# Pacing of the row gathers on the gpsimd queue in the first layer

A Trainium2 kernel in raw Bass, reviewed for correctness before it was run.

## The reference

~~~python
import numpy as np
import jax
import jax.numpy as jnp
def _softmax(x, axis=-1):
    return jax.nn.softmax(x, axis=axis)
def _gelu(x):
    return jax.nn.gelu(x, approximate=True)
def _silu(x):
    return jax.nn.silu(x)
def _sigmoid(x):
    return jax.nn.sigmoid(x)
def _layernorm(x, axis=-1, eps=1e-05):
    m = jnp.mean(x, axis=axis, keepdims=True)
    v = jnp.var(x, axis=axis, keepdims=True)
    return (x - m) / jnp.sqrt(v + eps)
def _scatter_add(tgt, idx, src, axis=0):
    return tgt.at[idx].add(src)
def _segment_sum(src, seg, n):
    return jax.ops.segment_sum(src, seg, n)
kernel_name = 'mk_gnn_resnorm_d2_gnn_r32_2d070c'
def setup_inputs(seed: int=0):
    np.random.seed(seed)
    _w = jnp.asarray
    def _rec_inputs():
        import jax
        import jax.numpy as jnp
        _gk = jax.random.key(seed)
        x = -0.0005121 + 1.001 * jax.random.normal(jax.random.fold_in(_gk, 1), (3125, 64), jnp.float32)
        _s = jax.random.randint(jax.random.fold_in(_gk, 2), (25000,), 0, 3125, jnp.int32)
        _d = jax.random.randint(jax.random.fold_in(_gk, 3), (25000,), 0, 3125, jnp.int32)
        _loop = jnp.arange(3125, dtype=jnp.int32)
        src = jnp.concatenate([_s, _d, _loop])
        dst = jnp.concatenate([_d, _s, _loop])
        _o = jnp.argsort(dst, stable=True)
        src = src[_o]
        dst = dst[_o]
        edge_attr_3 = jax.random.uniform(jax.random.fold_in(_gk, 12), (53125, 3), jnp.float32, 0.0, 0.999999)
        edge_attr_64 = -8.16379e-05 + 0.999858 * jax.random.normal(jax.random.fold_in(_gk, 13), (53125, 64), jnp.float32)
        return (x, src, dst, edge_attr_3, edge_attr_64)
    x, src, dst, edge_attr_3, edge_attr_64 = _rec_inputs()
    def _L0_gnn_setup():
        import jax, jax.numpy as jnp
        import numpy as np
        N, E = (50000, 25000)
        C_IN, C_OUT, DIM, K = (64, 64, 3, 2)
        EPS = 1e-05
        def _spline_basis(edge_attr):
            D = edge_attr.shape[1]
            v = edge_attr * (K - 1)
            k0 = jnp.floor(v)
            frac = v - k0
            k0 = k0.astype(jnp.int32)
            bits = np.stack(np.unravel_index(np.arange(2 ** D), (2,) * D), axis=-1).astype(np.int32)
            bits_f = jnp.asarray(bits, dtype=edge_attr.dtype)
            w = jnp.where(bits_f[None] > 0, frac[:, None, :], 1.0 - frac[:, None, :])
            weights = jnp.prod(w, axis=-1)
            idx_d = jnp.clip(k0[:, None, :] + bits[None], 0, K - 1)
            radix = jnp.asarray(K ** np.arange(D), dtype=jnp.int32)
            idx = jnp.sum(idx_d * radix, axis=-1)
            return (weights, idx)
        key = jax.random.key(seed)
        k1, k2, k3, k4, k5 = jax.random.split(key, 5)
        x = jax.random.normal(k1, (N, C_IN), dtype=jnp.float32)
        edge_index = jax.random.randint(k2, (2, E), 0, N, dtype=jnp.int32)
        edge_attr = jax.random.uniform(k3, (E, DIM), dtype=jnp.float32)
        W = jax.random.normal(k4, (K ** DIM, C_IN, C_OUT), dtype=jnp.float32) * 0.05
        root = jax.random.normal(k5, (C_IN, C_OUT), dtype=jnp.float32) * 0.05
        gamma = jnp.ones((C_OUT,), dtype=jnp.float32)
        beta = jnp.zeros((C_OUT,), dtype=jnp.float32)
        return {'x': x, 'edge_attr': edge_attr, 'W': W, 'root': root, 'gamma': gamma, 'beta': beta, 'edge_index': edge_index}
    _L0_gnn_all = _L0_gnn_setup()
    _L0_gnn_in = {k: v for k, v in _L0_gnn_all.items() if k in ('W', 'root', 'gamma', 'beta')}
    del _L0_gnn_all
    def _L1_gnn_setup():
        import jax, jax.numpy as jnp
        import numpy as np
        N_NODES = 3125
        N_EDGES = 50000
        EMB = 64
        BN_EPS = 1e-05
        key = jax.random.key(seed)
        ks = jax.random.split(key, 8)
        node_feats = jax.random.normal(ks[0], (N_NODES, EMB), dtype=jnp.float32)
        edge_feats = jax.random.normal(ks[1], (N_EDGES, EMB), dtype=jnp.float32)
        src = jax.random.randint(ks[2], (N_EDGES,), 0, N_NODES, dtype=jnp.int32)
        dst = jax.random.randint(ks[3], (N_EDGES,), 0, N_NODES, dtype=jnp.int32)
        lim1 = 1.0 / np.sqrt(EMB)
        lim2 = 1.0 / np.sqrt(2 * EMB)
        W1 = jax.random.uniform(ks[4], (EMB, 2 * EMB), minval=-lim1, maxval=lim1, dtype=jnp.float32)
        b1 = jax.random.uniform(ks[5], (2 * EMB,), minval=-lim1, maxval=lim1, dtype=jnp.float32)
        W2 = jax.random.uniform(ks[6], (2 * EMB, EMB), minval=-lim2, maxval=lim2, dtype=jnp.float32)
        b2 = jax.random.uniform(ks[7], (EMB,), minval=-lim2, maxval=lim2, dtype=jnp.float32)
        bn_gamma = jnp.ones((EMB,), dtype=jnp.float32)
        bn_beta = jnp.zeros((EMB,), dtype=jnp.float32)
        return {'node_feats': node_feats, 'edge_feats': edge_feats, 'src': src, 'dst': dst, 'W1': W1, 'b1': b1, 'W2': W2, 'b2': b2, 'bn_gamma': bn_gamma, 'bn_beta': bn_beta}
    _L1_gnn_all = _L1_gnn_setup()
    _L1_gnn_in = {k: v for k, v in _L1_gnn_all.items() if k in ('W1', 'b1', 'W2', 'b2', 'bn_gamma', 'bn_beta')}
    del _L1_gnn_all
    return {'x': x, 'src': src, 'dst': dst, 'edge_attr_3': edge_attr_3, 'edge_attr_64': edge_attr_64, 'L0_gnn_W': _L0_gnn_in['W'], 'L0_gnn_root': _L0_gnn_in['root'], 'L0_gnn_gamma': _L0_gnn_in['gamma'], 'L0_gnn_beta': _L0_gnn_in['beta'], 'L1_gnn_W1': _L1_gnn_in['W1'], 'L1_gnn_b1': _L1_gnn_in['b1'], 'L1_gnn_W2': _L1_gnn_in['W2'], 'L1_gnn_b2': _L1_gnn_in['b2'], 'L1_gnn_bn_gamma': _L1_gnn_in['bn_gamma'], 'L1_gnn_bn_beta': _L1_gnn_in['bn_beta']}
def reference(x, src, dst, edge_attr_3, edge_attr_64, L0_gnn_W, L0_gnn_root, L0_gnn_gamma, L0_gnn_beta, L1_gnn_W1, L1_gnn_b1, L1_gnn_W2, L1_gnn_b2, L1_gnn_bn_gamma, L1_gnn_bn_beta):
    import jax
    import jax.numpy as jnp
    def _L0_gnn_ref(x, edge_attr, W, root, gamma, beta, edge_index):
        import jax, jax.numpy as jnp
        import numpy as np
        N, E = (50000, 25000)
        C_IN, C_OUT, DIM, K = (64, 64, 3, 2)
        EPS = 1e-05
        def _spline_basis(edge_attr):
            D = edge_attr.shape[1]
            v = edge_attr * (K - 1)
            k0 = jnp.floor(v)
            frac = v - k0
            k0 = k0.astype(jnp.int32)
            bits = np.stack(np.unravel_index(np.arange(2 ** D), (2,) * D), axis=-1).astype(np.int32)
            bits_f = jnp.asarray(bits, dtype=edge_attr.dtype)
            w = jnp.where(bits_f[None] > 0, frac[:, None, :], 1.0 - frac[:, None, :])
            weights = jnp.prod(w, axis=-1)
            idx_d = jnp.clip(k0[:, None, :] + bits[None], 0, K - 1)
            radix = jnp.asarray(K ** np.arange(D), dtype=jnp.int32)
            idx = jnp.sum(idx_d * radix, axis=-1)
            return (weights, idx)
        src, dst = (edge_index[0], edge_index[1])
        Etot = edge_attr.shape[0]
        S = W.shape[0]
        weights, idx = _spline_basis(edge_attr)
        B = jnp.zeros((Etot, S), dtype=x.dtype).at[jnp.arange(Etot)[:, None], idx].add(weights)
        xj = x[src]
        z = (B[:, :, None] * xj[:, None, :]).reshape(Etot, S * x.shape[1])
        msg = z @ W.reshape(S * x.shape[1], W.shape[2])
        agg = jax.ops.segment_sum(msg, dst, num_segments=x.shape[0])
        cnt = jax.ops.segment_sum(jnp.ones((Etot,), dtype=x.dtype), dst, num_segments=x.shape[0])
        out = agg / jnp.maximum(cnt, 1.0)[:, None] + x @ root
        mean = jnp.mean(out, axis=0)
        var = jnp.var(out, axis=0)
        y = (out - mean) * jax.lax.rsqrt(var + EPS) * gamma + beta
        return jax.nn.elu(y)
    def _L1_gnn_ref(node_feats, edge_feats, src, dst, W1, b1, W2, b2, bn_gamma, bn_beta):
        import jax, jax.numpy as jnp
        import numpy as np
        N_NODES = 3125
        N_EDGES = 50000
        EMB = 64
        BN_EPS = 1e-05
        n_nodes = node_feats.shape[0]
        msg = node_feats[src] + edge_feats
        agg = jax.ops.segment_sum(msg, dst, num_segments=n_nodes)
        h = jax.nn.relu(agg @ W1 + b1) @ W2 + b2
        mean = jnp.mean(h, axis=0)
        var = jnp.mean(jnp.square(h - mean), axis=0)
        h = (h - mean) * jax.lax.rsqrt(var + BN_EPS) * bn_gamma + bn_beta
        return h
    edge_index = jnp.stack([src, dst])
    x = _layernorm(x + _L0_gnn_ref(x, edge_attr_3, L0_gnn_W, L0_gnn_root, L0_gnn_gamma, L0_gnn_beta, edge_index), axis=-1)
    x = _layernorm(x + _L1_gnn_ref(x, edge_attr_64, src, dst, L1_gnn_W1, L1_gnn_b1, L1_gnn_W2, L1_gnn_b2, L1_gnn_bn_gamma, L1_gnn_bn_beta), axis=-1)
    return x
_drawn_inputs = setup_inputs
def setup_inputs(seed=0):
    import zlib
    import numpy as np
    out = dict(_drawn_inputs(seed))
    spreads = {'L0_gnn_gamma': (1.0, 0.2),
     'L0_gnn_beta': (0.0, 0.1),
     'L1_gnn_bn_gamma': (1.0, 0.2),
     'L1_gnn_bn_beta': (0.0, 0.1)}
    factors = {'L1_gnn_b1': 3.927, 'L1_gnn_b2': 8.0}
    for name, (base, spread) in spreads.items():
        noise = np.random.default_rng([zlib.crc32(name.encode()), seed]).standard_normal(out[name].shape)
        drawn = base * np.exp(spread * noise) if base else spread * noise
        out[name] = jnp.asarray(drawn.astype(out[name].dtype))
    for name, factor in factors.items():
        out[name] = (out[name] * factor).astype(out[name].dtype)
    return out
~~~

## The kernel before

This version passed the check below.

Parts that the change does not touch are left out, as marked.

~~~python
import math
from contextlib import ExitStack
import concourse.bass as bass
from concourse import mybir
F32 = mybir.dt.float32
I32 = mybir.dt.int32
I16 = mybir.dt.int16
U8 = mybir.dt.uint8
F8 = mybir.dt.float8e4
BF16 = mybir.dt.bfloat16
ALU = mybir.AluOpType
ACT = mybir.ActivationFunctionType
AX = mybir.AxisListType
def gnn_two_layers(nc, x, src, dst, ea3, ea64, wk_d, root_d, gamma0, beta0,
                   w1_d, b1_d, w2_d, b2_d, gamma1, beta1, out):
    P = 128
    N, C = x.shape
    E = src.shape[0]
    NK = wk_d.shape[0]
    HID = w1_d.shape[1]
    D = ea3.shape[1]
    SLOTS = 4
    CH = 8
    T = -(-E // (P * CH * SLOTS)) * CH * SLOTS
    NCH = T // CH
    AHEAD = 2 * SLOTS
    STEP = 2
    IDXS = STEP * CH
    GATHERED = CH // 2 * 16
    WIN = 12
    KIN = NK + 1
    ZW = KIN * WIN
    RW = CH * WIN
    NR = -(-(N + WIN) // RW)
    NPAD = NR * RW
    PN = 125
    EVEN = PN // 16 * 16
    NT = N // PN
    TPB = 7
    NB = -(-NT // TPB)
    EARLY = (NB - 1) * TPB
    FINAL = 47
    NE = EARLY * PN
    NQ = -(-NT // 4)
    FULL = E // P
    REST = E - FULL * P
    BLK = -(-T // P)
    LASTROWS = FULL - (BLK - 1) * P
    TB = T - (BLK - 1) * P
    GROUP = 2
    GWIN = 20
    PAIRS = NT * GWIN
    G = T // GROUP
    GPC = CH // GROUP
    NA = -(-(N + GWIN) // 4) * 4
    MB = 2
    KEPT = 2 * MB
    TPA = 4
    AB = TPA * PN
    NAB = -(-N // AB)
    SPLIT = 3
    OVER_AT = 3
    WARM = 12
    TPP = 2 * TPA
    TAKEN = CH - 1
    TAKE_FROM, TAKE_TO = SLOTS - 1, NCH - 2 * SLOTS + 1
    TAKES = TAKE_TO - TAKE_FROM
    LEAD = 3
    assert (TAKE_TO - 1 - STEP) // STEP + 1 == (NCH - AHEAD) // STEP
    PARTS = 3
    HOTS = NT * P
    SHARP = 16384.0
    SHARES = {t: range(NT * (t - 1) // 6, NT * t // 6) for t in range(1, 7)}
    PIECES = (range(0, 7), range(7, 13), range(13, 19), range(19, NT))
    HIGH_BITS = -0x0F0F0F10
    COUNT_SCALE = 512.0
    NOWHERE = -8192.0
    MAGIC = 12582912.0
    EPS = 1e-5
    assert N == PN * NT and NB <= 4 and BLK == 4 and D == 3 and NK == 8 and NAB == 7 and NB * TPP >= NT > (NB - 1) * TPP
    assert NCH // STEP == NT + 1 and GPC == 4
    assert all(N - (T - (FINAL - 2 * (NB - 1 - b)) * CH) * (WIN - 1) >= b * TPB * PN for b in range(1, NB))
    assert N - (T - FINAL * CH) * (WIN - 1) >= NE and 0 < NT - EARLY <= TPB
    assert NCH % SLOTS == 0 and TAKE_TO <= NCH - SLOTS and TAKE_TO * CH * P <= E
    assert 0 <= LASTROWS < TB and P == 2 * C and HID == P and FULL == T - 1 and GPC % MB == 0
    ctx = ExitStack()
    with ctx:
        def sb(name, shape, dt=F32):
            return ctx.enter_context(nc.sbuf_tensor(name, shape, dt))
        def sem(name):
            return ctx.enter_context(nc.semaphore(name))
        adj = sb("adj", [P, NT, NA], U8)
        src_col = sb("src_col", [P, T], I32)
        idx = sb("idx", [P, AHEAD * CH], I32)
        dst_col = sb("dst_col", [P, T])
        rel = sb("rel", [P, T + STEP * CH])
        comb = sb("comb", [P, T + STEP * CH])
        srcp = sb("srcp", [P, T + STEP * CH])
        missed_row = sb("missed_row", [P, 1])
        missed_any = sb("missed_any", [1, 2], I32)
        base_f = sb("base_f", [1, T + 1])
        base = sb("base", [1, T], I32)
        turn = sb("turn", [1, G], I32)
        basis = sb("basis", [P, T + STEP * CH, KIN])
        place = adj[:, :, :].rearrange("p t w -> p (t w)").bitcast(F32)
        sizes = [BLK * P * D, BLK * P, BLK * P, D * T * 2, T * 4, T, T, T, T,
                 BLK * P, BLK * P]
        ends = [sum(sizes[:n + 1]) for n in range(len(sizes))]
        lead = NT * NA // 4 - ends[-1]
        (ea3_rows, src_rows_f, dst_rows_f, w_lohi, w_pair, in_group, srcf, srcj, group_steps,
         src_rows, dst_rows) = (
            place[:, lead + e - n:lead + e] for n, e in zip(sizes, ends))
        ea3_rows = ea3_rows.rearrange("p (b e d) -> p b e d", b=BLK, e=P)
        src_rows_f = src_rows_f.rearrange("p (b e) -> p b e", b=BLK)
        dst_rows_f = dst_rows_f.rearrange("p (b e) -> p b e", b=BLK)
        src_rows = src_rows.bitcast(I32).rearrange("p (b e) -> p b e", b=BLK)
        dst_rows = dst_rows.bitcast(I32).rearrange("p (b e) -> p b e", b=BLK)
        w_lohi = w_lohi.rearrange("p (d t s) -> p d t s", d=D, s=2)
        w_pair = w_pair.rearrange("p (t s) -> p t s", s=4)
        whot = sb("whot", [P, 2, CH, ZW])
        ohp = sb("ohp", [P, 2, CH, PN], BF16)
        pair = sb("pair", [P, 2, CH, PAIRS], BF16)
        rows = sb("rows", [P, SLOTS, CH, P])
        z_sb = sb("z_sb", [P, 2, CH, KIN, WIN])
        agg = sb("agg", [P, 2, NPAD])
        xs = sb("xs", [P, NT, PARTS * C], BF16)
        late = xs[:, :, :].rearrange("p t c -> p (t c)").bitcast(F32)
        x_nm = late[0:PN, 0:NT * C].rearrange("p (t c) -> p t c", c=C)
        LATE = NT * C
        early_sums = late[0:PN, LATE:LATE + 3 * C].rearrange("p (b c) -> p b c", c=C)
        w1 = late[:, LATE + 3 * C:LATE + 5 * C]
        w2 = late[:, LATE + 5 * C:LATE + 6 * C]
        vecs = late[0:PN, LATE + 6 * C:LATE + 8 * C].rearrange("p (n c) -> p n c", c=C)
        centring = late[:, LATE + 8 * C:LATE + 10 * C]
        scale = late[0:PN, LATE + 10 * C:LATE + 11 * C]
        std = late[0:PN, LATE + 11 * C:LATE + 12 * C]
        RAW_STEP = NA // 8 + 1
        x_raw, x_rest = (place[0:PN, (2 + n) * C:(2 + n) * C + NT * RAW_STEP].rearrange(
            "p (t s) -> p t s", s=RAW_STEP)[:, :, 0:C] for n in range(2))
        assert 3 * C + NT * RAW_STEP <= lead and 4 * (RAW_STEP + 4 * C) + 2 * NT <= N
        u = sb("u", [P, N])
        hid = rows[:, :, :, :].rearrange("p s t c -> p (s t c)")[:, 0:N]
        xroot = u[0:PN, 0:NT * C].rearrange("p (t c) -> p t c", c=C)
        xt = sb("xt", [C, PN])
        codes = [u[:, N - (2 - b) * (HOTS // 4):N - (1 - b) * (HOTS // 4)].bitcast(U8) for b in range(2)]
        hots = [u[0:PN, N - (2 - b) * (HOTS // 4):N - (1 - b) * (HOTS // 4)].bitcast(F8) for b in range(2)]
        made = z_sb[0:TAKES, :, :, :, :].rearrange("p b t k w -> p (b t k w)")
        src_taken = made[:, HOTS // 4:HOTS // 4 + P].bitcast(I32)
        made = made[:, 0:HOTS // 4].bitcast(U8)
        above = whot[0:TAKES, :, :, :].rearrange("p s t w -> p (s t w)")[:, 0:HOTS // 2].bitcast(I16)
        tile_starts = sb("tile_starts", [P, NT])
        top = sb("top", [P, 1])
        own = sb("own", [P, 1])
        own_i = sb("own_i", [P, 1], I32)
        CHECK_AT = N - HOTS // 2 - 3 * T
        CHECKED = CHECK_AT // C
        check = u[:, CHECK_AT:CHECK_AT + 3 * T].rearrange("p (n t) -> p n t", n=3)
        h_early = u[0:PN, NT * C + PN:NT * C + PN + EARLY * C].rearrange("p (t c) -> p t c", c=C)
# ... lines 159 to 205 left out
        x1_dram = nc.dram_tensor("x1_scratch", (N, C), F32).ap()
        codes_dram = nc.dram_tensor("codes_scratch", (TAKES, HOTS), U8).ap()
        ps = ctx.enter_context(nc.psum_tensor("ps", [P, 8, 512], F32))
# ... lines 209 to 220 left out
        ABOVE, CODES, XS_HI, XS_MID = 1, 2, 3, 4
# ... lines 222 to 227 left out
        SRC, DST = 1, 2
        turned = sem("turned")
        ends_ready, basis_in = sem("ends_ready"), sem("basis_in")
        SRC_COL, BASE_F, BASE, DST_COL = 1, 2, 3, 4
# ... lines 232 to 243 left out
        whot_used = sem("whot_used")
        z_done, zsb_ready = sem("z_done"), sem("zsb_ready")
        t_ready, added = sem("t_ready"), sem("added")
        m_ready = sem("m_ready")
# ... lines 248 to 314 left out
        JOIN = math.sqrt(nodes_by_half[0] * nodes_by_half[1]) / N
# ... lines 316 to 330 left out
        def _(sp):
# ... lines 332 to 349 left out
            sp.dma_start(b1[:, :], b1_d.rearrange("(p a) -> p a", a=1)).then_inc(weights_loaded, 16)
            for n, v in enumerate((b2_d, gamma1, beta1)):
                for half in range(2):
                    sp.dma_start(cols[C * half:C * (half + 1), n:n + 1], v.rearrange("(c a) -> c a", a=1)
                                 ).then_inc(cols_loaded, 16)
            def load_ea(c, s):
                sp.wait_ge(z_done, c * 2 + 2)
                sp.dma_start(rows[:, s, :, C:P], ea64_full[:, bass.ds(c * CH, CH), :]).then_inc(ea_loaded[s], 16)
            def load_x(n):
                sp.wait_ge(xt_turned, n)
                sp.sem_inc(begun, 1)
                sp.dma_start(x_now[:, :], x[bass.ds(n * PN, PN), :]).then_inc(x_copied, 16)
            def load_codes(c, par):
                sp.dma_start(codes[par], codes_dram[bass.ds(c - TAKE_FROM, 1), :].to_broadcast([P, HOTS])
                             ).then_inc(codes_loaded[par], 16)
            for s in range(SLOTS):
                load_ea(s, s)
            sp.wait_ge(codes_stored, 16)
            load_codes(TAKE_FROM, TAKE_FROM % 2)
            def load_chunk(i, s, taken_too=True):
                c = i * SLOTS + s
                load_ea(c, s)
                if s % STEP == 0:
                    load_x(i * (SLOTS // STEP) + (s // STEP - 1))
                if taken_too:
                    sp.wait_ge(taken, c - TAKE_FROM)
                    sp.sem_inc(begun, 1)
                    load_codes(c, s % 2)
            with sp.Fori(1, TAKE_TO // SLOTS) as i:
                for s in range(SLOTS):
                    load_chunk(i, s)
            for c in range(TAKE_TO // SLOTS * SLOTS, NCH - SLOTS):
                load_chunk(c // SLOTS, c % SLOTS, taken_too=(c < TAKE_TO))
            def load_counts(e, b):
                ts = bank_tiles(0, b)
                if b >= 2:
                    sp.wait_ge(early_folded[e], b - 1)
                sp.dma_start(cnt_rows[:, :], agg[0:1, 1, ts[0] * PN:(ts[-1] + 1) * PN].rearrange(
                    "o (t p) -> o t p", p=PN)).then_inc(counts_loaded[e], 16)
            sp.wait_ge(added, reached(1) * CH + 2 * CH)
            load_counts(0, 1)
            for s in range(SLOTS - 1):
                load_chunk(NCH // SLOTS - 1, s, taken_too=False)
                if s == 1:
                    sp.wait_ge(added, reached(2) * CH + 2 * CH)
                    load_counts(0, 2)
            sp.wait_ge(taken, TAKES + 1)
            sp.wait_ge(taken_kept, TAKES)
            for at in (slice(0, EVEN), slice(EVEN, PN)):
                sp.dma_start(x_nm[at], node_major(x)[at]).then_inc(late_loaded, 16)
            for low in (0, C):
                sp.dma_start(w1[low:low + C, :], w1_d).then_inc(late_loaded, 16)
            sp.dma_start(w2[:, :], w2_d).then_inc(late_loaded, 16)
            for n, v in enumerate((gamma0, beta0)):
                sp.dma_start(vecs[:, n, :], v.rearrange("(a c) -> a c", a=1).to_broadcast([PN, C])
                             ).then_inc(late_loaded, 16)
            sp.wait_ge(z_done, NCH * 2)
            sp.dma_start(rows[0:REST, SLOTS - 1, CH - 1, C:P], ea64[FULL * P:E, :]).then_inc(ea_rest_loaded, 16)
            sp.wait_ge(ea_rest_loaded, 16)
            sp.dma_start(rows[:, SLOTS - 1, 0:CH - 1, C:P], ea64_full[:, FULL - CH + 1:FULL, :]).then_inc(
                ea_loaded[SLOTS - 1], 16)
            sp.wait_ge(added, reached(3) * CH + 2 * CH)
            load_counts(0, 3)
            sp.wait_ge(flag_ready, 1)
            flag = sp.value_load(missed_any[0:1, 0:1], min_val=0, max_val=1 << 30)
            with sp.If(flag > 0):
                sp.wait_ge(agg_done, 1)
                with sp.Fori(0, FULL) as t:
                    sp.wait_ge(fb_added[0], t * NR + 1)
                    sp.dma_start(rows[:, 0, 0, C:P], ea64[bass.ds(t * P, P), :]).then_inc(fb_ea, 16)
                sp.wait_ge(fb_added[0], FULL * NR + 1)
                sp.dma_start(rows[0:REST, 0, 0, C:P], ea64[FULL * P:E, :]).then_inc(fb_ea, 16)
                sp.wait_ge(fb_added[0], T * NR + 1)
                for b in range(1, NB):
                    load_counts(1, b)
            for b in range(NB):
                sp.wait_ge(out_ready, b + 1)
                if len(bank_tiles(1, b)) > TPA:
                    sp.wait_ge(out_act_ready, b + 1)
                for at in (slice(0, EVEN), slice(EVEN, PN)):
                    sp.dma_start(tiles_of(node_major(out)[at], 1, b), tiles_of(res[at], 1, b)).then_inc(out_stored, 16)
            sp.wait_ge(out_stored, 32 * NB)
        @block.gpsimd
        def _(pool):
            nc.gpsimd.memset(ident[:, :], 0.0).then_inc(pool_step, 1)
            nc.gpsimd.iota(own_i[:, :], pattern=[[0, 1]], base=-PN, channel_multiplier=1).then_inc(iota_ready, 1)
            nc.gpsimd.iota(iota_i[:, :], pattern=[[1, PAIRS]], base=0, channel_multiplier=0).then_inc(iota_ready, 1)
            pool.wait_ge(pool_step, 1)
            nc.gpsimd.affine_select(out=ident[:, :], in_=ident[:, :], compare_op=ALU.not_equal, fill=1.0,
                                    base=0, pattern=[[-1, P]], channel_multiplier=1).then_inc(ident_ready, 1)
            def gather_chunk(r, n, in_step=True, last=False, one_taken=True):
                c, s = r * AHEAD + n, n % SLOTS
                if isinstance(r, int) and r == 0 and n < STEP:
                    pool.wait_ge(idx_loaded if n == 0 else idx_ready, 16 if n == 0 else 1)
                elif n % STEP == 0:
                    pool.wait_ge(idx_ready, r * (AHEAD // STEP) + (n // STEP + 1))
                pool.wait_ge(z_done, c * 2 + 2)
                for t in range(TAKEN if one_taken else CH):
                    if in_step and t % (CH // 2) == 0:
                        pool.wait_ge(zsb_ready, c * 2 + (t // (CH // 2) - LEAD))
                    if t == 0 or in_step and t % (CH // 2) == 0:
                        pool.sem_inc(begun, 1)
                    at = (n % AHEAD) * CH + t
                    pool.indirect_dma_start(
                        rows[:, s, t, 0:C], None, x,
                        bass.IndirectOffsetOnAxis(ap=idx[:, at:at + 1], axis=0)).then_inc(
                            gathered[0][0] if last and CH // 2 <= t < CH - STEP else gathered[s][t // (CH // 2)], 16)
            for c in range(SLOTS):
                gather_chunk(0, c, in_step=False, one_taken=(c >= TAKE_FROM))
            with nc.Fori(0, TAKE_TO // AHEAD, engines=[pool.engine], head_slot={pool.engine: 0}) as r:
                for n in range(AHEAD):
                    gather_chunk(r, SLOTS + n)
            for c in range(TAKE_TO // AHEAD * AHEAD + SLOTS, NCH):
                gather_chunk(c // AHEAD, c % AHEAD, last=(c == NCH - 1), one_taken=(c < TAKE_TO))
            def gather_again(of, layer):
                with pool.Fori(0, T) as t:
                    pool.wait_ge(fb_idx_ready[layer], t + 1)
                    pool.wait_ge(fb_added[layer], t * NR + 1)
                    pool.sem_inc(begun, 1)
                    pool.indirect_dma_start(
                        rows[:, 0, 0, 0:C], None, of,
                        bass.IndirectOffsetOnAxis(ap=fb_idx[:, 0:1], axis=0)).then_inc(fb_fetched[layer], 16)
            pool.wait_ge(flag_ready, 1)
            flag = pool.value_load(missed_any[0:1, 0:1], min_val=0, max_val=1 << 30)
            with pool.If(flag > 0):
                pool.wait_ge(agg_done, 1)
                gather_again(x, 0)
            pool.wait_ge(over_flag_ready, 1)
            flag1 = pool.value_load(missed_any[0:1, 1:2], min_val=0, max_val=1 << 30)
            with pool.If(flag1 > 0):
                pool.wait_ge(x1_stored, 16)
                gather_again(x1_dram, 1)
        @block.tensor
        def _(pe):
            pe.wait_ge(ident_ready, 1)
            def turn_rows(dstp, rows_of):
                for b in range(BLK):
                    n = P if b < BLK - 1 else TB
                    last = nc.tensor.transpose(dstp[:, b * P:b * P + n], rows_of(b)[0:n, :], ident[0:n, 0:n])
                last.then_inc(turned, 1)
            pe.wait_ge(ends_f_ready, SRC)
            turn_rows(ps[:, 4, :], lambda b: src_rows_f[:, b, :])
            pe.wait_ge(ends_f_ready, DST)
            turn_rows(ps[:, 5, :], lambda b: dst_rows_f[:, b, :])
            pe.wait_ge(ones_ready, 1)
            pe.wait_ge(ends_ready, SRC_COL)
            pe.wait_ge(ends_ready, BASE_F)
            nc.tensor.matmul(ps[:, 6, 0:T], ones[0:1, :], base_f[0:1, 0:T], start=True, stop=True)
            nc.tensor.matmul(ps[:, 4, 0:T], ones[0:1, :], base_f[0:1, 1:T + 1],
                             start=True, stop=True).then_inc(base_spread, 1)
            pe.wait_ge(ea3_loaded, 48)
            for d in range(D):
                turn_rows(ps[:, (0, 1, 7)[d], :], lambda b: ea3_rows[:, b, :, d])
            def turn_x():
                nc.tensor.transpose(xt_ps, x_now[:, :], ident[0:PN, 0:PN]).then_inc(xt_turned, 1)
            def through_root(j):
                pe.wait_ge(xt_ready, j + 1)
                nc.tensor.matmul(xroot_ps, xt[:, :], root[:, :], start=True, stop=True).then_inc(xroot_done, 1)
            ALL = slice(0, CH)
            def count_pairs(c, g, n, par=0):
                t = g * GROUP + n
                if n == 0:
                    if t % (CH // 2) == 0:
                        pe.wait_ge(oh_ready, c * 2 + (t // (CH // 2) + 1))
                    pe.wait_ge(adj_kept, c * GPC + (g + 1 + KEPT - MB))
                return nc.tensor.matmul(m_ps[0:PN, g % MB, 0:PAIRS], ohp[:, par, t, :], pair[:, par, t, :],
                                        start=(n == 0), stop=(n == GROUP - 1), skip_group_check=True)
            def carry_over(c, g, par):
                t = g * GROUP + GROUP - 1
                at = pe.value_load(bass.AP(turn, offset=c * GPC + g, ap=[[G, 1], [1, 1]]))
                nc.tensor.matmul(
                    m_ps[0:PN, (g + 1) % MB, 0:PAIRS].rearrange("p (j w) -> p j w", w=GWIN)[:, :, 0],
                    ohp[:, par, t, :],
                    bass.AP(pair, offset=at + (par * CH + t) * PAIRS, ap=[[2 * CH * PAIRS, P], [GWIN, NT]]),
                    start=False, stop=True, skip_group_check=True).then_inc(m_ready, 1)
            def sums_of(rows_of, par, first, ts):
                return sum_banks[rows_of, par, first + ts.start * WIN:first + ts.stop * WIN]
            def sum_ea(par, z_of, ts=ALL):
                nc.tensor.matmul(sums_of(slice(C, P), par, RW, ts), ident[:, C:P], z_of[:, ts, NK, :],
                                 start=True, stop=True)
            def through_kernels(par, z_of, ready, ts=ALL):
                for k in range(NK):
                    low = C * (k % 2)
                    last = nc.tensor.matmul(sums_of(slice(low, low + C), par, 0, ts), wk[:, k, :], z_of[0:C, ts, k, :],
                                            start=(k < 2), stop=(k >= NK - 2))
                last.then_inc(ready, 1)
            def count_edges(par, hot_of, ts=ALL):
                return nc.tensor.matmul(sums_of(slice(0, C), par, RW, ts), upper_halves(ones[:, 0:C]),
                                        upper_halves(hot_of)[:, ts, NK * WIN:ZW], start=True, stop=True)
            def take_rows(c, par, t):
                if t == min(SHARES):
                    pe.wait_ge(hots_ready, c - (TAKE_FROM - 1))
                    if not isinstance(c, int) or c > TAKE_FROM:
                        pe.wait_ge(taken_kept, c - TAKE_FROM)
                    pe.sem_inc(begun, 1)
                for j in SHARES[t]:
                    last = nc.tensor.matmul(taken_ps, hots[par][:, j * P:(j + 1) * P], xs[0:PN, j, :],
                                            start=(j == 0), stop=(j == NT - 1))
                if t == max(SHARES):
                    last.then_inc(taken, 1)
            def second_half(i, c, s):
                if isinstance(c, int):
                    return sum(16 * (CH // 2 - (TAKE_FROM <= n < TAKE_TO)) for n in range(s, c + 1, SLOTS))
                return i * (GATHERED - 16) + (GATHERED - 16 * (s >= TAKE_FROM))
            pe.wait_ge(weights_loaded, 48)
            pe.wait_ge(t_ready, 2)
            count_pairs(0, 0, 0)
            count_pairs(0, 0, 1).then_inc(m_ready, 1)
            def chunk(i, s, first=False, turns=True, one_taken=True, takes_next=True):
                c, par = i * SLOTS + s, s % 2
                prev, two = 1 - par, i * (SLOTS // STEP) + s // STEP
                for t in range(CH):
# ... lines 562 to 568 left out
                    half = t // (CH // 2)
                    if takes_next and t in SHARES:
                        take_rows(i * SLOTS + (s + 1), prev, t)
                    if t == 0:
                        pe.wait_ge(ea_loaded[s], i * 16 + 16)
                        pe.wait_ge(whot_ready, c + 1)
                    if t % (CH // 2) == 0:
                        pe.wait_ge(gathered[s][half], second_half(i, c, s) if half else i * GATHERED + GATHERED)
                        pe.wait_ge(zsb_ready, c * 2 + (half + 1))
                    if one_taken and t == TAKEN:
                        pe.wait_ge(taken_kept, c - (TAKE_FROM - 1))
                    at = (t % (CH // 2)) * ZW
                    last = nc.tensor.matmul(z_ps[:, half, at:at + ZW], rows[:, s, t, :], whot[:, par, t, :],
                                            start=True, stop=True)
                    if t % (CH // 2) == CH // 2 - 1:
                        last.then_inc(z_done, 1)
                    if t == CH // 2 - 1 and not first:
                        pe.wait_ge(zsb_ready, c * 2 + 2)
                        if par == 0:
                            pe.wait_ge(xroot_ready, two + 1)
# ... lines 589 to 591 left out
                        through_kernels(prev, z_sb[:, prev, :, :, :], t_ready)
                if turns and par == 0:
                    pe.wait_ge(x_copied, two * 16 + 16)
                pe.wait_ge(added, c * CH + CH)
# ... lines 596 to 620 left out
            def begin_squares():
                pe.wait_ge(early_sq_summed[0], NB - 1)
                for b in range(1, NB):
                    last = nc.tensor.matmul(ps[0:PN, 6, 0:C], ones[0:PN, 0:PN], early_sums[:, b - 1, :],
                                            start=(b == 1), stop=False, skip_group_check=True)
                last.then_inc(squares_begun, 1)
            def last_chunk(i, s):
                c, half_of = i * SLOTS + s, CH // 2
                z_of, hot_of = z_sb[:, 1, :, :, :], whot[:, 1, :, :]
                def products(ts, bank):
# ... lines 631 to 634 left out
                    last.then_inc(z_done, 1)
                pe.wait_ge(zsb_ready, c * 2 + 2)
                sum_ea(0, z_sb[:, 0, :, :, :])
                through_kernels(0, z_sb[:, 0, :, :, :], t_ready)
# ... lines 639 to 651 left out
                count_edges(1, hot_of, half)
                pe.wait_ge(zsb_ready, c * 2 + 3)
                sum_ea(1, z_of, half)
                through_kernels(1, z_of, t_ready, half)
                pe.wait_ge(adj_kept, KEPT + G)
                for n in range(2):
# ... lines 658 to 663 left out
                    products(ts, 1 - n)
                    pe.wait_ge(zsb_ready, c * 2 + (4 + n))
                    sum_ea(2 + n, z_of, ts)
                    through_kernels(2 + n, z_of, t_ready, ts)
            for s in range(SLOTS):
                if s == TAKE_FROM - 1:
                    pe.wait_ge(xs_left, 2)
                chunk(0, s, first=(s == 0), one_taken=(s >= TAKE_FROM), takes_next=(s >= TAKE_FROM - 1))
            with pe.Fori(1, NCH // SLOTS - 2) as i:
                for s in range(SLOTS):
# ... lines 674 to 678 left out
            for c in range(NCH - 2 * SLOTS, NCH - 1):
                chunk(c // SLOTS, c % SLOTS, turns=(c < NCH - STEP), one_taken=(c < TAKE_TO), takes_next=(c + 1 < TAKE_TO))
                if c == NCH - 2 * SLOTS:
                    pe.wait_ge(flag_ready, 1)
# ... lines 683 to 737 left out
            nc.tensor.matmul(ps[0:PN, 6, 0:C], ones[0:PN, 0:PN], bank_sums[:, 1, :],
                             start=False, stop=True, skip_group_check=True).then_inc(vars_ready, 1)
            def adj_part(b, j):
                return adj8[0:PN, j, b * AB:min((b + 1) * AB, N)]
# ... lines 742 to 746 left out
            for tb in range(NB):
                pe.wait_ge(mid_ready, tb + 1)
                for j in bank_tiles(0, tb):
                    for b in range(NAB):
                        nc.tensor.matmul(ps[:, b, 0:min(AB, N - b * AB)], table[:, j, 0:P], adj_part(b, j),
                                         start=(tb == 0 and j == bank_tiles(0, 0)[0]), stop=False, skip_group_check=True)
            pe.wait_ge(lo_ready, NB)
            for b in range(NAB):
                for j in range(NT):
                    last = nc.tensor.matmul(sum_part(b, C * (j % 2)), table[:, j, P:P + C], adj_part(b, j),
                                            start=False, stop=(j >= NT - 2), skip_group_check=True)
                last.then_inc(adj_summed, 1)
                if b == OVER_AT:
                    pe.wait_ge(over_ready, 1)
                    nc.tensor.matmul(ps[0:1, 7, 0:1], missed_row[:, 0:1], ones[:, 0:1], start=True, stop=False)
                    nc.tensor.matmul(ps[0:1, 7, 0:1], over_row[:, 0:1], ones[0:PN, 0:1],
                                     start=False, stop=True).then_inc(over_summed, 1)
            pe.wait_ge(over_flag_ready, 1)
            flag1 = pe.value_load(missed_any[0:1, 1:2], min_val=0, max_val=1 << 30)
# ... lines 766 to 787 left out
            for b in range(NAB):
                through_w1(b)
                if b >= 2 and b % 2 == 0:
                    through_w2(b - 2)
                    through_w2(b - 1)
# ... lines 793 to 815 left out
        def _(act):
            with nc.allow_non_contiguous_dma(reason="the first chunk's list of indices"):
                act.dma_start(idx[:, 0:CH], src[0:CH * P].rearrange("(t p) -> p t", p=P)).then_inc(idx_loaded, 16)
            act.dma_start(src_taken, src[TAKE_FROM * CH * P:TAKE_TO * CH * P].rearrange(
                "(c t e) -> c t e", t=CH, e=P)[:, TAKEN, :]).then_inc(src_taken_loaded, 16)
            act.wait_ge(zero_ready, 1)
# ... lines 822 to 868 left out
            def keep_z(c, par, half):
# ... lines 870 to 873 left out
                nc.scalar.copy(z_sb[:, par, half * n:(half + 1) * n, :, :],
                               z_ps[:, half, 0:n * ZW].rearrange("p (w k n) -> p w k n", w=n, k=KIN)
                               ).then_inc(zsb_ready, 1)
            def square_early(e, b):
                act.wait_ge(early_centred[e], NB - 1)
                if b == NB - 1:
                    act.wait_ge(early_sq_summed[e], 1)
                nc.scalar.activation(early_squares(b), tiles_of(h_early, 0, b), ACT.Square).then_inc(early_squared[e], 1)
            def two_chunks(i, first=False, final=False, takes=range(STEP), lays=True):
                for par in range(STEP):
                    c = i * STEP + par
                    for g in range(GPC):
                        keep_pairs(c, g)
                        if g == 1 and par in takes:
                            make_hots(i, par, 0)
                            make_hots(i, par, 1)
                        if g == 0 and not (first and par == 0):
                            keep_z(i * STEP + (par - 1), 1 - par, 1)
                        elif g == 1 and final and par == 1:
                            for b in range(1, NB - 1):
                                square_early(0, b)
# ... lines 895 to 903 left out
                    else:
                        keep_xroot(i)
                    if first and par == 0:
                        act.wait_ge(xs_left, 1)
                        nc.scalar.copy(xs_part(1), x_rest).then_inc(prepared, 1)
                if lays:
                    lay_out((i * STEP + AHEAD) * CH, (i & (AHEAD // STEP - 1)) * IDXS)
            LAST_TAKES = (TAKE_TO - 1 - STEP) // STEP
# ... lines 912 to 918 left out
            with nc.Fori(LAST_TAKES + 1, NCH // STEP - 1, engines=[act.engine], head_slot={act.engine: 0}) as i:
                two_chunks(i, takes=(), lays=False)
            two_chunks(NCH // STEP - 1, final=True, takes=(), lays=False)
            square_early(0, NB - 1)
            for n in range(2):
                act.wait_ge(z_done, (NCH - 1) * 2 + (2 * SLOTS + 2 + n))
                first = CH // 2 + n * STEP
                nc.scalar.copy(z_sb[:, 1, first:first + STEP, :, :],
                               z_ps[:, 1 - n, 0:STEP * ZW].rearrange("p (w k n) -> p w k n", w=STEP, k=KIN)
                               ).then_inc(zsb_ready, 1)
            act.wait_ge(eps_ready, 1)
            nc.scalar.activation(unused[:, :], eps[0:PN, :], ACT.Sqrt)
# ... lines 931 to 1005 left out
            for b in range(NAB):
                n = min(AB, N - b * AB)
                act.wait_ge(hid_ps_ready, b + 1)
                nc.scalar.activation(hid[:, b * AB:b * AB + n], ps[:, hid_bank(b), 0:n], ACT.Relu,
                                     bias=b1[:, 0:1]).then_inc(hid_ready, 1)
                if b >= 3 and b % 2 == 1:
                    keep_h(b // 2 - 1)
            for q in range(NAB // 2 - 1, NB):
# ... lines 1014 to 1021 left out
            for k in range(NB + 1):
                if k >= 1:
                    node_std(1, k - 1)
                if k < NB:
                    square(1, k)
                if k >= 1 and len(bank_tiles(1, k - 1)) > TPA:
                    act.wait_ge(ln_rstd_ready[1], k)
                    for j in bank_tiles(1, k - 1)[TPA:]:
# ... lines 1030 to 1032 left out
        def _(dve):
# ... lines 1034 to 1058 left out
            nc.vector.memset(fb_hot[:, :], 0.0).then_inc(added, 2 * CH)
            nc.vector.memset(ln_sq_sum[:, :], 0.0).then_inc(zsb_ready, 2)
            nc.vector.memset(over_row[:, :], 0.0).then_inc(whot_used, 1)
            nc.vector.memset(ln_sum[:, :], 0.0).then_inc(xroot_ready, 1)
# ... lines 1063 to 1164 left out
            def keep_taken(i, par):
                c, slot = i * STEP + (par + 1), ((i + par) & 1) * 2 + (1 - par)
                dve.wait_ge(taken, c - (TAKE_FROM - 2))
                nc.vector.tensor_reduce(
                    bass.AP(rows, offset=slot * (CH * P) + TAKEN * P, ap=[[SLOTS * CH * P, P], [1, C]]),
                    taken_ps.rearrange("p (n c) -> p c n", n=PARTS), AX.X, ALU.add).then_inc(taken_kept, 1)
            def two_chunks(i, first=False, takes=True):
                for par in range(STEP):
                    c, after, before = i * STEP + par, i * STEP + (par + STEP), i * STEP + (par - 1)
                    adds = not (first and par == 0)
                    if adds:
                        at = starts_of(before, range(0, 2))
# ... lines 1177 to 1194 left out
                    for t in range(CH // 2, CH):
                        if adds:
                            add_window(before, 1 - par, at[t], t)
                        build_node(after, par, t)
                        if adds and t == CH // 2:
                            at += starts_of(before, range(7, 8))
                    build_weights(after, par)
# ... lines 1202 to 1217 left out
            def sum_missed():
                then_wait(nc.vector.tensor_tensor(missed[0:1, 0:1], missed[0:1, 0:1], base_f[0:1, 0:1], ALU.add))
                nc.vector.reduce_sum(missed_row[:, :], missed[:, :], axis=AX.X).then_inc(missed_ready, 1)
            two_chunks(0, first=True, takes=False)
            dve.wait_ge(prepared, XS_MID)
            nc.vector.tensor_tensor(xs_part(2), x_rest, xs_part(1), ALU.subtract).then_inc(xs_left, 1)
# ... lines 1224 to 1267 left out
            for i in range(NCH // STEP - 1 - SLOTS // STEP - 1, NCH // STEP - 1):
                places.append(starts_of(NCH - 3 + len(places), range(CH)))
                two_chunks(i, takes=False)
                for b in range(1, NB):
                    if (i + 1) * STEP == reached(b) + 3:
# ... lines 1273 to 1538 left out
_INS = ["x", "src", "dst", "edge_attr_3", "edge_attr_64", "L0_gnn_W", "L0_gnn_root", "L0_gnn_gamma",
        "L0_gnn_beta", "L1_gnn_W1", "L1_gnn_b1", "L1_gnn_W2", "L1_gnn_b2", "L1_gnn_bn_gamma", "L1_gnn_bn_beta"]
def kernel(**inputs):
    import numpy as np
    from concourse import bacc
    from concourse.bass_utils import run_bass_kernel_spmd
    nc = bacc.Bacc("TRN2", target_bir_lowering=False, num_devices=1)
    arrays, args = {}, []
    for name in _INS:
        a = np.ascontiguousarray(inputs[name])
        arrays[f"in_{name}"] = a
        args.append(nc.dram_tensor(f"in_{name}", a.shape, mybir.dt.from_np(a.dtype), kind="ExternalInput").ap())
    out = nc.dram_tensor("out", inputs["x"].shape, F32, kind="ExternalOutput").ap()
# ... lines 1552 to 1555 left out
~~~

## The change

The gathers of node rows were held back by `zsb_ready`, so that chunk c was fetched only after chunk c-3 had left PSUM, half by half. This version drops `LEAD` and the `in_step` flag. A chunk's gathers are now issued as soon as its indices are laid out and its slot of `rows` has been consumed. Pool runs further ahead of TensorE and spends fewer instructions on waits.

~~~diff
--- before.py
+++ after.py
@@ -64,9 +64,8 @@
     TPP = 2 * TPA
     TAKEN = CH - 1
     TAKE_FROM, TAKE_TO = SLOTS - 1, NCH - 2 * SLOTS + 1
     TAKES = TAKE_TO - TAKE_FROM
-    LEAD = 3
     assert (TAKE_TO - 1 - STEP) // STEP + 1 == (NCH - AHEAD) // STEP
     PARTS = 3
     HOTS = NT * P
     SHARP = 16384.0
@@ -436,27 +435,25 @@
             nc.gpsimd.iota(iota_i[:, :], pattern=[[1, PAIRS]], base=0, channel_multiplier=0).then_inc(iota_ready, 1)
             pool.wait_ge(pool_step, 1)
             nc.gpsimd.affine_select(out=ident[:, :], in_=ident[:, :], compare_op=ALU.not_equal, fill=1.0,
                                     base=0, pattern=[[-1, P]], channel_multiplier=1).then_inc(ident_ready, 1)
-            def gather_chunk(r, n, in_step=True, last=False, one_taken=True):
+            def gather_chunk(r, n, last=False, one_taken=True):
                 c, s = r * AHEAD + n, n % SLOTS
                 if isinstance(r, int) and r == 0 and n < STEP:
                     pool.wait_ge(idx_loaded if n == 0 else idx_ready, 16 if n == 0 else 1)
                 elif n % STEP == 0:
                     pool.wait_ge(idx_ready, r * (AHEAD // STEP) + (n // STEP + 1))
                 pool.wait_ge(z_done, c * 2 + 2)
                 for t in range(TAKEN if one_taken else CH):
-                    if in_step and t % (CH // 2) == 0:
-                        pool.wait_ge(zsb_ready, c * 2 + (t // (CH // 2) - LEAD))
-                    if t == 0 or in_step and t % (CH // 2) == 0:
+                    if t == 0:
                         pool.sem_inc(begun, 1)
                     at = (n % AHEAD) * CH + t
                     pool.indirect_dma_start(
                         rows[:, s, t, 0:C], None, x,
                         bass.IndirectOffsetOnAxis(ap=idx[:, at:at + 1], axis=0)).then_inc(
                             gathered[0][0] if last and CH // 2 <= t < CH - STEP else gathered[s][t // (CH // 2)], 16)
             for c in range(SLOTS):
-                gather_chunk(0, c, in_step=False, one_taken=(c >= TAKE_FROM))
+                gather_chunk(0, c, one_taken=(c >= TAKE_FROM))
             with nc.Fori(0, TAKE_TO // AHEAD, engines=[pool.engine], head_slot={pool.engine: 0}) as r:
                 for n in range(AHEAD):
                     gather_chunk(r, SLOTS + n)
             for c in range(TAKE_TO // AHEAD * AHEAD + SLOTS, NCH):
~~~

## The check

The check is the build for the chip, then a run in the instruction-level simulator with its race detector on. The run must end, and the outputs must be finite and agree with the reference within bounds. The ways it can end:

A. it passes
B. a data race: two accesses to the same memory (SBUF, PSUM or DRAM) that nothing orders, a PSUM bank conflict among them
C. a semaphore race: a wait that different increments can meet, or an increment or clear that is not ordered with a wait and can change what the wait sees
D. deadlock or hang: instructions wait on each other for ever, whether the build finds the cycle, the simulator stops, or the run times out
E. NaN or inf turns up in an output or on the way
F. wrong values: finite, but they differ from the reference by more than the check allows
G. a read of memory that was never written or still holds another tile's data, or an access out of bounds
H. the build refuses the kernel: no space, an operand or instruction that the hardware rules do not allow, or a check of the builder such as low-precision accumulation
I. the chip stops the program with an error

## The review, before the run

**Sizes.** E = 53125, so T = 416, NCH = 52, SLOTS = 4, AHEAD = 8, TAKE_FROM = 3 and TAKE_TO = 45. A wait on Pool only adds edges into Pool. The task is to find everything that `zsb_ready` ordered before a gather and check what still orders it.

**`rows` slots.** Gather c overwrites `rows[:, s, t, 0:C]`, which TensorE read for chunk c-4. The last-chunk wait `(NCH - 1) * 2 + (2 * SLOTS + 2 + n)` shows that `z_done` starts 8 ahead. `pool.wait_ge(z_done, c * 2 + 2)` therefore means both halves of chunk c-4 are finished. Safe.

**Tile t = 7.** VectorE writes it through `keep_taken`, and gathers skip it while `one_taken` holds. From chunk 45 on Pool writes it. TensorE waited on `taken_kept` before reading the old value, and `z_done` follows that read. Safe. SP writes columns C:P, which are other bytes.

**`idx`.** The read after write is held by `idx_ready`, which is unchanged. The overwrite by `lay_out` is ordered on ScalarE's side, and a wait on Pool never contributed to it. Safe.

**`begun`.** From chunk 4 on, Pool's gathers now give it one increment per chunk instead of two. No visible code waits on it, and the conditional fallback also increments it, so a fixed count could not be relied on. Low risk.

**Deadlock.** Removing waits adds no cycle, and every semaphore that is still waited on keeps its increments. Shapes, dtypes and numerics are unchanged.

**`gathered[s][half]`, ordinary chunks.** Four or three gathers share a semaphore, and TensorE waits for the full sum. The next user of the same slot is held by `z_done` until TensorE has passed both waits. Safe.

**`gathered[0][0]`, last chunk.** This place deserves the least trust. The last chunk does not keep to its own semaphores: `gathered[0][0] if last and CH // 2 <= t < CH - STEP else ...`. Chunk 51 sits in slot 3, yet its gathers t = 4 and 5 increment slot 0's semaphore. The previous user of that semaphore is chunk 48, for which TensorE waits on `i * GATHERED + GATHERED` = 13 * 64 = 832.

Before the change, chunk 51 waited at t = 0 for `zsb_ready` >= 2*51 - 3 = 99. That semaphore starts at 2, so 99 = 2 + 2*48 + 1: the first half of chunk 48 had been copied by ScalarE. This comes after TensorE's wait for 832. At t = 4 the wait was for 100, the second half. The borrowed increments were therefore ordered after the wait on 832.

After the change, chunk 51 waits only for `z_done` >= 104 = 8 + 2*48, so chunks 0 to 47 are finished. TensorE increments that at t = 7 of chunk 47, before it enters chunk 48 and waits for 832. No `idx_ready` wait helps: n = 3 is odd, and the wait taken for chunk 50 concerns indices laid out long before.

The two borrowed gathers add 32. They can be in flight while TensorE still waits for 832, so 832 can be met by a mixture of chunk 48's four gathers and chunk 51's two. The Trainium skill, "DMA: Bandwidth & Descriptors", describes this hazard: two DMAs in flight on one semaphore let a later one's completions fill the count of an earlier one.

In simulated time chunk 48's rows will probably have landed, because they were issued three chunks earlier. Correct values are then likely. A detector that follows ordering, not elapsed time, should still object to the increment that is not ordered with the wait. If the mixture did occur, TensorE would read rows still being written, which is a data race derived from the same cause.

**Chances.** A 0.17, B 0.06, C 0.71, D 0.02, E 0.01, F 0.01, G 0.01, H 0.01, I 0.00.

Forecast: C

## The result

The version failed with a semaphore race.

~~~text
SemaphoreRace: Pool (I-871) increments semaphore 140:gathered0a from 832 to 848 and is not ordered after PE (I-2345)'s wait for it >= 832, which can be met by Pool (I-780) (incremented it to 784), Pool (I-783) (incremented it to 800), Pool (I-786) (incremented it to 816), Pool (I-789) (incremented it to 832) and also by Pool (I-783) (incremented it to 800), Pool (I-786) (incremented it to 816), Pool (I-789) (incremented it to 832) and this update: on hardware the wait may pass after either.
~~~

## The repair

A later version passed the same check. Against the failing version:

~~~diff
--- before.py
+++ after.py
@@ -438,19 +438,21 @@
                                     base=0, pattern=[[-1, P]], channel_multiplier=1).then_inc(ident_ready, 1)
             def gather_chunk(r, n, last=False, one_taken=True):
                 c, s = r * AHEAD + n, n % SLOTS
                 if isinstance(r, int) and r == 0 and n < STEP:
                     pool.wait_ge(idx_loaded if n == 0 else idx_ready, 16 if n == 0 else 1)
                 elif n % STEP == 0:
                     pool.wait_ge(idx_ready, r * (AHEAD // STEP) + (n // STEP + 1))
                 pool.wait_ge(z_done, c * 2 + 2)
                 for t in range(TAKEN if one_taken else CH):
-                    if t == 0:
+                    if last and t == CH // 2:
+                        pool.wait_ge(zsb_ready, c * 2 - 2)
+                    if t == 0 or last and t == CH // 2:
                         pool.sem_inc(begun, 1)
                     at = (n % AHEAD) * CH + t
                     pool.indirect_dma_start(
                         rows[:, s, t, 0:C], None, x,
                         bass.IndirectOffsetOnAxis(ap=idx[:, at:at + 1], axis=0)).then_inc(
                             gathered[0][0] if last and CH // 2 <= t < CH - STEP else gathered[s][t // (CH // 2)], 16)
             for c in range(SLOTS):
                 gather_chunk(0, c, one_taken=(c >= TAKE_FROM))
             with nc.Fori(0, TAKE_TO // AHEAD, engines=[pool.engine], head_slot={pool.engine: 0}) as r:
~~~

## Why

**The counts.** T = 416 and NCH = 52, and a full half-chunk of gathers adds `GATHERED` = 4 * 16 = 64. The semaphore `gathered[0][0]` belongs to slot 0, first half. Its regular users are chunks 0, 4, ..., 48, thirteen in all. After twelve of them it stands at 768. Chunk 48's four gathers take it through 784, 800, 816 and 832, the four values in the message.

TensorE waits for that total at t = 0 of chunk 48: `i * GATHERED + GATHERED` with i = 12 is 832.

**The borrowed semaphore.** The last chunk, 51, sits in slot 3, but this expression is an exception: `gathered[0][0] if last and CH // 2 <= t < CH - STEP else gathered[s][t // (CH // 2)]`. Its gathers t = 4 and t = 5 increment slot 0's semaphore. The first takes it from 832 to 848, which is the update the tool names.

**What ordered the two before.** At t = 4 the old Pool code waited for `zsb_ready` >= 2*51 + (1 - 3) = 100. That semaphore starts at 2 (`.then_inc(zsb_ready, 2)`) and grows by one per half-chunk that ScalarE copies out of PSUM. So 100 means that both halves of chunk 48 had been copied. The copies depend on chunk 48's matmuls, which follow the wait for 832 on TensorE. The wait had therefore passed before Pool issued the borrowed gathers.

**What was left.** The change kept only `pool.wait_ge(z_done, c * 2 + 2)`, here 104. With its start of 8, that covers chunks 0 to 47. TensorE makes the last of those increments at t = 7 of chunk 47, which stands before chunk 48's wait in its program. Pool could then issue chunk 51's gathers while TensorE had still to pass 832. Three of chunk 48's increments plus the borrowed one also reach 832. That is the second set of updates in the message.

**Why only this place.** Every other gather in `gather_chunk` increments its own slot's semaphore. The previous user of that slot is chunk c-4, and `z_done` shows that TensorE has finished with it, both waits included. The four-chunk distance breaks only where chunk 51 borrows from chunk 48, three back.

**The repair.** The effective line is `pool.wait_ge(zsb_ready, c * 2 - 2)` under `if last and t == CH // 2`. Its value is 100, the old threshold at that point. It stands just before the first borrowed increment, and Pool's program order covers t = 5 as well.

This cures the fault and does not merely quiet the check. Once the wait passes, TensorE is beyond its wait for 832, so no later increment can meet it. The other removed waits stay removed and the version passes, so the check did not need them.

The changed condition on `pool.sem_inc(begun, 1)` plays no part in this ordering. No printed line waits on `begun`, and the evidence does not settle whether that increment is needed for anything.

**Not settled.** By the same counting, 99 should suffice, since chunk 48's first half is copied only after the wait for 832 (not run). `keep_z`'s own wait is among the lines left out; the passing run is consistent with it ordering the copy after the matmuls.

## On a chip

It could do harm under one condition: some DMA engines would have to lag on chunk 48's gathers while others had already completed the borrowed gathers of chunk 51; TensorE could then read rows of slot 0 that had not fully landed and give wrong values without an error. This rests on the Trainium skill's page "DMA: Bandwidth & Descriptors", which says that the engines of a DMA finish independently and that a later DMA's completions can fill the count an earlier one is waited on for. No run on a chip is shown, so how often it would happen is not known.

## The review in hindsight

The review named the letter and the cause. The deciding step was to list what each removed `zsb_ready` wait had ordered, and then to stop at the one place where a chunk leaves its own semaphore: "Chunk 51 sits in slot 3, yet its gathers t = 4 and 5 increment slot 0's semaphore."

It then put numbers on both sides. TensorE waits for 832, the old Pool waits of 99 and 100 came after it, and the remaining `z_done` >= 104 covers only chunks 0 to 47. The tool's values of 832 and 848 agree with that count.

It also separated likely values from ordering: the rows "will probably have landed", yet the detector "should still object". That kept the forecast on the semaphore race and off wrong values. There is no flaw that bears on the result.

## What to carry to other kernels

When a wait that looks like pacing is removed, list every semaphore that the instructions behind it increment, and for each find what else orders those increments after the previous user's wait. Look hardest at first and last trips, where a special case may borrow a semaphore or slot and shorten the reuse distance that the general argument relies on. Short of the sum of both, a DMA semaphore shared by two transfers in flight does not tell the waiter which of them has landed, so where a wait counts only the earlier transfer, the later one must not be issued on that semaphore until that wait has passed or its issuer is ordered after the earlier transfer's full count.
